# A change to a kernel

A Trainium2 kernel in Tile for eight cores. Each change is traced through the code before it is run; then its result is given, and at the end why.

## The inputs

From the reference program:

~~~python
kernel_name = 'mk_perceiver_d1_seqx_r4_2c4d3d'
~~~

The reference program's inputs, by name, type and shape, before any split over the cores:

~~~text
x: bfloat16 [32, 64, 256]
ctx_1024: bfloat16 [32, 1601, 256]
fside_1x16xSxS2_0: bfloat16 [1, 16, 64, 1601]
L0_xattn_wq: bfloat16 [256, 16, 16]
L0_xattn_bq: bfloat16 [16, 16]
L0_xattn_wk: bfloat16 [256, 16, 16]
L0_xattn_bk: bfloat16 [16, 16]
L0_xattn_wv: bfloat16 [256, 16, 16]
L0_xattn_bv: bfloat16 [16, 16]
L0_xattn_wo: bfloat16 [16, 16, 256]
L0_xattn_bo: bfloat16 [256]
L0_attn_Wq: bfloat16 [256, 2048]
L0_attn_Wk: bfloat16 [256, 256]
L0_attn_Wv: bfloat16 [256, 256]
L0_attn_Wg: bfloat16 [256, 96]
L0_attn_Wo: bfloat16 [2048, 256]
L0_ffn_W_router: bfloat16 [256, 8]
L0_ffn_b_router: bfloat16 [8]
L0_ffn_W1: bfloat16 [8, 256, 1024]
L0_ffn_b1: bfloat16 [8, 1024]
L0_ffn_W2: bfloat16 [8, 1024, 256]
L0_ffn_b2: bfloat16 [8, 256]
~~~

## The kernel

This version passes the check below. Lines that stand in the diff are not repeated here, as marked.

~~~python
# ... lines 1 to 3 stand in the diff
BF = mybir.dt.bfloat16
F32 = mybir.dt.float32
ACT = mybir.ActivationFunctionType
ALU = mybir.AluOpType
AX = mybir.AxisListType
NB = 4
S = 64
D = 256
LK = 1601
# ... lines 13 to 18 stand in the diff
def _constants():
    ident = np.eye(128, dtype=np.float32)
    r = np.arange(128)
    qmask = np.stack([((r % 64) // 16 == hh) * 0.25 for hh in range(4)], 1)
    em = np.stack([((r // 16) % 2 == e) * 1.0 for e in range(2)], 1)
    tail = (r >= 128 - (LK - 1536)).astype(np.float32)[:, None]
    key, b = r % 64, r // 64
    q = np.arange(64)
    cm = np.zeros((128, 2, 64), np.float32)
    for bb in range(2):
        cm[:, bb, :] = (b[:, None] == bb) & (q[None, :] >= key[:, None])
    mean = np.stack([(b == bb) / 64.0 for bb in range(2)], 1)
    sel = np.zeros((128, 2, 2, 128), np.float32)
    for bb in range(2):
        for rr in range(2):
            sel[63 + 64 * bb, bb, rr, 64 * rr : 64 * rr + 64] = 1.0
    cols = np.concatenate([qmask, em, tail], 1).astype(np.float32)
    big = np.concatenate(
        [ident, cm.reshape(128, -1), mean, sel.reshape(128, -1)], 1
    ).astype(ml_dtypes.bfloat16)
    return cols, big
def kernel(tc, ins, outs):
    nc = tc.nc
    PE, ACTE, DVE, POOL, SP = nc.tensor, nc.scalar, nc.vector, nc.gpsimd, nc.sync
    out = outs[0]
    x_d = ins["x"].rearrange("b s d -> (b s) d")
    ctx_d = ins["ctx_1024"]
    bias_d = ins["fside_1x16xSxS2_0"].rearrange("o h q k -> (o h q) k")
# ... lines 47 to 71 stand in the diff
            return t
# ... lines 73 to 150 stand in the diff
            for t in range(2):
                PE.transpose(tp[:, t, :], xn[:, 128 * t : 128 * t + 128], ident)
            r = wp.tile([128, 2, 128], BF, name=name, tag="xnT")
# ... lines 154 to 160 stand in the diff
            xnT = to_T(xn, "xn1T")
            for c in range(2):
                qp = ppt([128, 128])
                for t in range(2):
                    PE.matmul(qp[:], lhsT=wq[:, t, c], rhs=xnT[:, t, :], start=t == 0, stop=t == 1)
                for hh in range(4):
                    DVE.tensor_scalar(
                        Qb[:, c, 2 * h : 2 * h + 2, hh, :],
# ... lines 169 to 184 stand in the diff
                    kp = ppt([128, 512])
                    for t in range(2):
                        PE.matmul(
                            kp[:, :n], lhsT=wk[:, t, c], rhs=cT[:, t, n0 : n0 + n],
# ... lines 189 to 194 stand in the diff
                    for j in range(m):
                        for t in range(2):
                            PE.matmul(
# ... lines 198 to 238 stand in the diff
            DVE.tensor_tensor(tt[:], av[:, 0], rs[:], ALU.mult)
            for a in range(2):
# ... lines 241 to 264 stand in the diff
                    for r in range(2):
                        PE.matmul(kp[64 * r : 64 * r + 64, v, :], lhsT=aWk[:, t, 64 * v : 64 * v + 64],
# ... lines 267 to 272 stand in the diff
            for t in range(2):
                PE.matmul(vp[:, 256:352], lhsT=xT[:, t, :], rhs=aWg[:, t, :], start=t == 0, stop=t == 1)
            Vx = wp.tile([128, 4, 65], BF, name="aVx", tag="aVx")
            DVE.memset(Vx[:, :, 64:65], 1.0)
            DVE.tensor_copy(Vx[:, :, 0:64], vp[:, 0:256].rearrange("p (v d) -> p v d", v=4))
            ez = wp.tile([128, 96], F32, name="ez", tag="ez")
            ACTE.activation(ez[:], vp[:, 256:352], ACT.Exp, scale=-1.0)
            DVE.tensor_scalar(ez[:], ez[:], 1.0, None, ALU.add)
            gt = wp.tile([128, 96], F32, name="gt", tag="gt")
            DVE.reciprocal(gt[:], ez[:])
            g3 = gt[:].rearrange("p (h j) -> p h j", j=3)
            gs = wp.tile([128, 32], F32, name="gs", tag="gs")
# ... lines 285 to 335 stand in the diff
                for r in range(2):
                    PE.matmul(vmp[64 * r : 64 * r + 64, v, :], lhsT=Vx[:, v, 0:64], rhs=meanc,
                              start=True, stop=True)
            gcp = cp_[:, 16:48].rearrange("p (b m) -> p b m", b=2)
            for b in range(2):
                for r in range(2):
                    PE.matmul(gcp[:, b], lhsT=selc[:, b, r, :], rhs=gc[:, :, r],
                              start=r == 0, stop=r == 1)
            vm = wp.tile([128, 4, 2], F32, name="vm", tag="vm")
            DVE.tensor_copy(vm[:], vmp)
            cv = wp.tile([128, 16, 2], F32, name="cv", tag="cv")
            for b in range(2):
# ... lines 348 to 379 stand in the diff
            top = wp.tile([128, 8], F32, name="top", tag="top")
            DVE.max(top[:], lgt[:])
            dl = wp.tile([128, 8], F32, name="dl", tag="dl")
            DVE.tensor_scalar(dl[:], lgt[:], top[:, 0:1], None, ALU.subtract)
            ex = wp.tile([128, 8], F32, name="ex", tag="ex")
            ACTE.activation(ex[:], dl[:], ACT.Exp)
            wm = wp.tile([128, 8], F32, name="wm", tag="wm")
            ws = wp.tile([128, 1], F32, name="ws", tag="ws")
            DVE.scalar_tensor_tensor(wm[:], lgt[:], top[:, 1:2], ex[:], ALU.is_ge, ALU.mult,
                                     accum_out=ws[:])
            wr = wp.tile([128, 1], F32, name="wr", tag="wr")
            DVE.reciprocal(wr[:], ws[:])
# ... lines 392 to 437 stand in the diff
            inc = cc.remote_dma_broadcast_einops(
                every[:], fin[:].rearrange("p h d -> p (h d)"), remote_sem=recv, repeat="R p f -> S p R f")
            cc.wait_inc(recv, inc, acquire=[every[:]])
        out_v = out.rearrange("b s d -> (b s) d").rearrange("(r h p) d -> p r h d", r=8, h=2)
        for h in range(2):
            SP.dma_start(out=out_v[:, :, h, :], in_=every[:].rearrange("p r (h d) -> p r h d", h=2)[:, :, h, :])
~~~

## The check

Each version is built for the chip and then run in the instruction-level simulator with its race detector on. The run must end, and the outputs must be finite and agree with the reference within bounds. A version can fail by a data race, a semaphore race, a deadlock, NaN or inf, wrong values, a read of memory that it has not written, or a refusal by the build. The simulator fills memory that was never written with NaN and refuses most reads of bytes that still belong to an earlier tile. Tile gives a tile its slot at its first write; tiles of one tag take their slots in the order in which the code first writes them, while other ready work may be reordered; a deadlock over slots is found when the kernel is built. The race detector takes semaphore waits and drains, with what follows from them, as order. Queue order serves between TensorE's matmuls and transposes, except in the row-tile case below; on another engine it does not order a compute instruction's write after an earlier compute instruction's read, whatever the distance. It also counts as data races, when nothing orders them, two engines on one PSUM bank and 32-partition quadrant, reads included; two matmuls from different row tiles of one tiling mode into one bank and quadrant; and two Pool instructions in which different Q7 cores both read or both write the same 16 partitions, the cores being counted from each operand's start partition. A wait on an engine's compute instruction covers its earlier compute instructions. Most reads of SBUF or PSUM bytes last written under another tensor's name are refused, padding included.

## Change 1, to the kernel above

~~~diff
--- before.py
+++ after.py
@@ -1,3 +1,4 @@
+import contextlib
 import numpy as np
 import ml_dtypes
 from concourse import bass, mybir
@@ -13,6 +14,8 @@
 NKT = 13
 KEYS0 = [k * 128 for k in range(12)] + [LK - 128]
 EPS = 1e-5
+NRING = 5
+FILL = [1500] * 7 + [2000] * 7 + [4200] * 14
 def input_shard_spec():
     every = ("core_a", "core_b", "hbm")
     return {"x": (every, None, None), "ctx_1024": (every, None, None)}
@@ -47,25 +50,17 @@
     cols_np, big_np = _constants()
     cols_d = nc.inline_tensor(cols_np, name="kc_cols")
     big_d = nc.inline_tensor(big_np, name="kc_big")
-    import contextlib
     with contextlib.ExitStack() as st:
         cp = st.enter_context(tc.sbuf_pool(name="consts", bufs=1))
         wp = st.enter_context(tc.sbuf_pool(name="work", bufs=2))
         lgp = st.enter_context(tc.psum_pool(name="lgp", bufs=2))
         avp = st.enter_context(tc.psum_pool(name="avp", bufs=1))
         pp = st.enter_context(tc.psum_pool(name="pp", bufs=3))
+        st.enter_context(tc.manual_schedule(engines={mybir.EngineType.PE}))
         def ppt(shape, dt=F32):
             return pp.tile(shape, dt, name="pp_t", tag="pp")
-        x_sb = cp.tile([128, 2, D], BF, name="x_sb")
-        SP.dma_start(out=x_sb[:], in_=x_d.rearrange("(h p) d -> p h d", p=128))
-        big = cp.tile([128, big_np.shape[1]], BF, name="big")
-        SP.dma_start(out=big[:], in_=big_d[:, :])
-        cols = cp.tile([128, cols_np.shape[1]], F32, name="cols")
-        SP.dma_start(out=cols[:], in_=cols_d[:, :])
-        ident = big[:, 0:128]
-        cmask = big[:, 128:256].rearrange("p (b q) -> p b q", b=2)
-        meanc = big[:, 256:258]
-        selc = big[:, 258:770].rearrange("p (b r m) -> p b r m", b=2, r=2)
+        def wide(shape, dt=F32):
+            return lgp.tile(shape, dt, name="lg", tag="lg")
         def wload(name, ap, shape, eng=SP):
             t = cp.tile(shape, BF, name=name)
             eng.dma_start(out=t[:], in_=ap)
@@ -73,78 +68,94 @@
         def w2d(n):
             a = ins[n]
             return a.rearrange("d h k -> d (h k)") if len(a.shape) == 3 else a
-        def qk_load(name):
-            t = cp.tile([128, 2, 2, 128], BF, name=name)
-            v = w2d("L0_xattn_" + name).rearrange("(t p) (g c r) -> t c p g r", p=128, g=2, c=2)
-            for i in range(2):
-                for c in range(2):
-                    SP.dma_start(out=t[:, i, c, :].rearrange("p (g r) -> p g r", g=2), in_=v[i, c])
-            return t
-        wk = qk_load("wk")
+        def tpm(n):
+            return w2d(n).rearrange("(t p) m -> p t m", p=128)
         ctxT = {}
         def load_ctx(b):
             t = wp.tile([128, 2, NKT * 128], BF, name="ctxT", tag="ctxT")
             SP.dma_start_transpose(out=t[:, :, 0:1536], in_=ctx_d[b, 0:1536, :])
             SP.dma_start_transpose(out=t[:, :, 1536:1664], in_=ctx_d[b, LK - 128 : LK, :])
             ctxT[b] = t
+        big = cp.tile([128, big_np.shape[1]], BF, name="big")
+        x_sb = cp.tile([128, 2, D], BF, name="x_sb")
+        cols = cp.tile([128, cols_np.shape[1]], F32, name="cols")
+        eb = cp.tile([128, NKT, 1024], BF, name="eb", tag="eb")
+        wk0 = wload("wk0", tpm("L0_xattn_wk"), [128, 2, 256], ACTE)
+        ACTE.dma_start(out=x_sb[:], in_=x_d.rearrange("(h p) d -> p h d", p=128))
         load_ctx(0)
-        wq = qk_load("wq")
-        wv = wload("wv", w2d("L0_xattn_wv").rearrange("(t p) m -> p t m", p=128), [128, 2, 256])
+        ACTE.dma_start(out=big[:], in_=big_d[:, :])
+        wq0 = wload("wq0", tpm("L0_xattn_wq"), [128, 2, 256], ACTE)
+        ACTE.dma_start(out=cols[:], in_=cols_d[:, :])
+        ident = big[:, 0:128]
+        cmask = big[:, 128:256].rearrange("p (b q) -> p b q", b=2)
+        meanc = big[:, 256:258]
+        selc = big[:, 258:770].rearrange("p (b r m) -> p b r m", b=2, r=2)
         stage = cp.tile([70, 128], BF, name="stage")
-        SP.dma_start(out=stage[0:64, :], in_=ins["L0_ffn_b1"].rearrange("e (c p) -> (e c) p", p=128))
+        POOL.dma_start(out=stage[0:64, :], in_=ins["L0_ffn_b1"].rearrange("e (c p) -> (e c) p", p=128))
         for i, n in enumerate(("L0_xattn_bk", "L0_xattn_bq")):
             v = ins[n].rearrange("(g c h) k -> c g (h k)", g=2, c=2)
-            SP.dma_start(
+            POOL.dma_start(
                 out=stage[64 + 2 * i : 66 + 2 * i, :].rearrange("c (g r) -> c g r", g=2), in_=v
             )
-        SP.dma_start(out=stage[68:70, :], in_=ins["L0_xattn_bv"].rearrange("(a h) k -> a (h k)", a=2))
-        eb = cp.tile([128, NKT, 1024], BF, name="eb", tag="eb")
-        for k0 in (0, 384, 768, 1152):
-            SP.dma_start_transpose(
-                out=eb[:, k0 // 128 : k0 // 128 + 3, :], in_=bias_d[:, k0 : k0 + 384]
-            )
-            if k0 == 0:
-                load_ctx(1)
-        SP.dma_start_transpose(out=eb[:, 12:13, :], in_=bias_d[:, LK - 128 : LK])
+        POOL.dma_start(out=stage[68:70, :], in_=ins["L0_xattn_bv"].rearrange("(a h) k -> a (h k)", a=2))
+        wv = wload("wv", tpm("L0_xattn_wv"), [128, 2, 256], POOL)
+        def load_bias(k, n):
+            k0 = KEYS0[k]
+            SP.dma_start_transpose(out=eb[:, k : k + n, :], in_=bias_d[:, k0 : k0 + 128 * n])
+        load_bias(0, 2)
+        load_bias(2, 4)
+        load_ctx(1)
+        load_bias(6, 6)
+        load_bias(12, 1)
         wo = wload("wo", ins["L0_xattn_wo"].rearrange("(a h) k f -> (h k) a f", a=2), [128, 2, 256])
         bo = wload("bo", ins["L0_xattn_bo"].rearrange("(o f) -> o f", o=1), [1, 256])
-        aWk = wload("aWk", ins["L0_attn_Wk"].rearrange("(t p) m -> p t m", p=128), [128, 2, 256])
-        aWv = wload("aWv", ins["L0_attn_Wv"].rearrange("(t p) m -> p t m", p=128), [128, 2, 256])
-        aWg = wload("aWg", ins["L0_attn_Wg"].rearrange("(t p) m -> p t m", p=128), [128, 2, 96])
-        aWq = wload("aWq", ins["L0_attn_Wq"].rearrange("(t p) m -> p t m", p=128), [128, 2, 2048])
+        load_ctx(2)
+        aWk = wload("aWk", tpm("L0_attn_Wk"), [128, 2, 256])
+        aWv = wload("aWv", tpm("L0_attn_Wv"), [128, 2, 256])
+        aWg = wload("aWg", tpm("L0_attn_Wg"), [128, 2, 96])
+        aWq = wload("aWq", tpm("L0_attn_Wq"), [128, 2, 2048])
         aWo = wload("aWo", ins["L0_attn_Wo"].rearrange("(m p) f -> p m f", p=128), [128, 16, 256])
-        fWr = wload("fWr", ins["L0_ffn_W_router"].rearrange("(t p) m -> p t m", p=128), [128, 2, 8])
+        fWr = wload("fWr", tpm("L0_ffn_W_router"), [128, 2, 8])
         fbr = wload("fbr", ins["L0_ffn_b_router"].rearrange("(o f) -> o f", o=1), [1, 8])
         fb2 = wload("fb2", ins["L0_ffn_b2"][:, :], [8, 256])
-        load_ctx(2)
         load_ctx(3)
-        W1 = cp.tile([128, 8, 2, 1024], BF, name="W1")
-        W2 = cp.tile([128, 8, 8, 256], BF, name="W2")
-        w1_v = ins["L0_ffn_W1"].rearrange("e (t p) f -> p e t f", p=128)
-        w2_v = ins["L0_ffn_W2"].rearrange("e (c p) f -> p e c f", p=128)
-        for e in range(0, 8, 2):
-            SP.dma_start(out=W1[:, e : e + 2], in_=w1_v[:, e : e + 2])
-            SP.dma_start(out=W2[:, e : e + 2], in_=w2_v[:, e : e + 2])
+        w1_v = ins["L0_ffn_W1"].rearrange("e (t p) f -> e p t f", p=128)
+        w2_v = ins["L0_ffn_W2"].rearrange("e (c p) f -> e p c f", p=128)
+        Wt = {}
+        def load_expert(key, e):
+            w1 = wp.tile([128, 2, 1024], BF, name="W1", tag="W1", bufs=NRING)
+            w2 = wp.tile([128, 8, 256], BF, name="W2", tag="W2", bufs=NRING)
+            SP.dma_start(out=w1[:], in_=w1_v[e])
+            SP.dma_start(out=w2[:], in_=w2_v[e])
+            Wt[key] = (w1, w2)
+        for e in range(NRING):
+            load_expert((0, e), e)
         ones = cp.tile([128, 128], BF, name="ones")
         DVE.memset(ones[:], 1.0)
-        epsc = cp.tile([128, 1], F32, name="epsc")
-        DVE.memset(epsc[:], EPS)
-        stp = ppt([128, 70], BF)
-        PE.transpose(stp[:], stage[:], ident[0:70, 0:70])
+        epsc = cp.tile([128, 2], F32, name="epsc")
+        DVE.memset(epsc[:, 0:1], EPS)
+        DVE.memset(epsc[:, 1:2], -0.5)
+        wk = cp.tile([128, 2, 2, 128], BF, name="wk")
+        wq = cp.tile([128, 2, 2, 128], BF, name="wq")
+        for dst, src in ((wk, wk0), (wq, wq0)):
+            for t in range(2):
+                DVE.tensor_copy(
+                    dst[:, t].rearrange("p c (g r) -> p c g r", g=2),
+                    src[:, t].rearrange("p (g c r) -> p c g r", g=2, c=2))
         bcol = cp.tile([128, 70], F32, name="bcol")
-        DVE.tensor_copy(bcol[:], stp[:])
         b1c = lambda e, c: bcol[:, e * 8 + c : e * 8 + c + 1]
         bkc = lambda c: bcol[:, 64 + c : 65 + c]
         bqc = lambda c: bcol[:, 66 + c : 67 + c]
         bvc = lambda c: bcol[:, 68 + c : 69 + c]
+        tailm = cols[:, 6:7]
         def layernorm(xt, name):
             stt = wp.tile([128, 6], F32, name=name + "s", tag="ln_s")
             mv = wp.tile([128, 2], F32, name=name + "m", tag="ln_m")
             DVE.bn_stats(stt[:], xt)
             DVE.bn_aggr(mv[:], stt[:])
             ln = wp.tile([128, 2], F32, name=name + "l", tag="ln_l")
-            ACTE.activation(ln[:, 0:1], mv[:, 1:2], ACT.Ln, bias=epsc[:])
-            ACTE.activation(ln[:, 1:2], ln[:, 0:1], ACT.Exp, scale=-0.5)
+            POOL.tensor_tensor(ln[:, 0:1], mv[:, 1:2], epsc[:, 0:1], ALU.add)
+            POOL.tensor_tensor(ln[:, 1:2], ln[:, 0:1], epsc[:, 1:2], ALU.pow)
             return mv[:, 0:1], ln[:, 1:2]
         def to_T(xn, name):
             tp = ppt([128, 2, 128], BF)
@@ -154,7 +165,7 @@
             DVE.tensor_copy(r[:], tp[:])
             return r
         Qb = cp.tile([128, 2, 4, 4, 64], BF, name="Qb")
-        for h in range(2):
+        def queries(h):
             mean, rstd = layernorm(x_sb[:, h, :], "ln1")
             xn = wp.tile([128, D], BF, name="xn1", tag="xn")
             DVE.tensor_scalar(xn[:], x_sb[:, h, :], mean, rstd, ALU.subtract, ALU.mult)
@@ -169,16 +180,17 @@
                         qp[:].rearrange("p (b q) -> p b q", b=2),
                         bqc(c), cols[:, hh : hh + 1], ALU.add, ALU.mult,
                     )
-        tailm = cols[:, 6:7]
         def exp_bias(k):
             ACTE.activation(eb[:, k, :], eb[:, k, :], ACT.Exp)
             if k == NKT - 1:
                 DVE.tensor_scalar(eb[:, k, :], eb[:, k, :], tailm, None, ALU.mult)
-        ctxo = cp.tile([128, 2, NB, 64], BF, name="ctxo")
+        ctxo = cp.tile([128, 2, 2, NB, 64], BF, name="ctxo")
+        KTs, Vs = {}, {}
         def project(b):
             cT = ctxT[b]
-            KT = wp.tile([128, 2, NKT * 128], BF, name="KT", tag="KT")
-            V = wp.tile([128, NKT, 256], BF, name="V", tag="V")
+            KT = wp.tile([128, 2, NKT * 128], BF, name="KT", tag="KT", bufs=3)
+            V = wp.tile([128, NKT, 256], BF, name="V", tag="V", bufs=3)
+            KTs[b], Vs[b] = KT, V
             for n0 in range(0, NKT * 128, 512):
                 n = min(512, NKT * 128 - n0)
                 for c in range(2):
@@ -189,6 +201,7 @@
                             start=t == 0, stop=t == 1,
                         )
                     DVE.tensor_scalar(KT[:, c, n0 : n0 + n], kp[:, :n], bkc(c), None, ALU.add)
+                    yield n
                 for k in range(n0 // 128, (n0 + n) // 128, 2):
                     m = min(2, NKT - k)
                     vp = ppt([128, 2, 256])
@@ -198,41 +211,50 @@
                                 vp[:, j, :], lhsT=cT[:, t, (k + j) * 128 : (k + j + 1) * 128],
                                 rhs=wv[:, t, :], start=t == 0, stop=t == 1,
                             )
-                    DVE.tensor_copy(V[:, k : k + m, :], vp[:, :m, :])
-            return KT, V
-        def xattn(b, KT, V):
-            av = avp.tile([128, 2, 2, 2, 64], F32, name="av", tag="av")
-            for k in range(NKT):
-                if b == 0:
-                    exp_bias(k)
-                lg = lgp.tile([128, 2, 512], F32, name="lg", tag="lg")
-                for c in range(2):
-                    for g in range(2):
-                        PE.matmul(
-                            lg[:, g, 256 * c : 256 * c + 256],
-                            lhsT=KT[64 * g : 64 * g + 64, c, k * 128 : k * 128 + 128],
-                            rhs=Qb[64 * g : 64 * g + 64, c, b, :, :],
-                            start=True, stop=True,
-                        )
-                E_t = wp.tile([128, 1024], BF, name="E_t", tag="E", bufs=3)
-                ACTE.activation(E_t[:], lg[:].rearrange("p a n -> p (a n)"), ACT.Exp)
-                P_t = E_t[:].rearrange("p (a i n) -> p a i n", a=2, i=4)
-                eng = POOL if k % 4 == 3 else DVE
-                eng.tensor_tensor(E_t[:], E_t[:], eb[:, k, :], ALU.mult)
-                for a in range(2):
-                    for i in range(4):
-                        PE.matmul(
-                            av[32 * i : 32 * i + 32, 0, a],
-                            lhsT=V[:, k, (4 * a + i) * 32 : (4 * a + i) * 32 + 32],
-                            rhs=P_t[:, a, i, :],
-                            start=(k == 0 and a == 0), stop=k == NKT - 1, skip_group_check=True,
-                        )
+                    if (k // 2) % 2:
+                        ACTE.activation(V[:, k : k + m, :], vp[:, :m, :], ACT.Copy)
+                    else:
+                        DVE.tensor_copy(V[:, k : k + m, :], vp[:, :m, :])
+                    yield 256 * m
+        def logits(b, k):
+            KT = KTs[b]
+            lg = wide([128, 2, 512])
+            for c in range(2):
+                for g in range(2):
+                    PE.matmul(
+                        lg[:, g, 256 * c : 256 * c + 256],
+                        lhsT=KT[64 * g : 64 * g + 64, c, k * 128 : k * 128 + 128],
+                        rhs=Qb[64 * g : 64 * g + 64, c, b, :, :],
+                        start=True, stop=True,
+                    )
+            E_t = wp.tile([128, 1024], BF, name="E_t", tag="E", bufs=4)
+            ACTE.activation(E_t[:], lg[:].rearrange("p a n -> p (a n)"), ACT.Exp)
+            eng = POOL if k % 4 == 2 else DVE
+            eng.tensor_tensor(E_t[:], E_t[:], eb[:, k, :], ALU.mult)
+            return E_t
+        avs = {}
+        def weighted(b, k, E_t):
+            V = Vs[b]
+            P_t = E_t[:].rearrange("p (a i n) -> p a i n", a=2, i=4)
+            if k == 0:
+                avs[b] = avp.tile([128, 2, 2, 2, 64], F32, name="av", tag="av")
+            av = avs[b]
+            for a in range(2):
                 for i in range(4):
                     PE.matmul(
-                        av[32 * i : 32 * i + 32, 1],
-                        lhsT=ones[:, 0:32], rhs=P_t[:, :, i, :],
-                        start=False, stop=k == NKT - 1, skip_group_check=True,
+                        av[32 * i : 32 * i + 32, 0, a],
+                        lhsT=V[:, k, (4 * a + i) * 32 : (4 * a + i) * 32 + 32],
+                        rhs=P_t[:, a, i, :],
+                        start=(k == 0 and a == 0), stop=k == NKT - 1, skip_group_check=True,
                     )
+            for i in range(4):
+                PE.matmul(
+                    av[32 * i : 32 * i + 32, 1],
+                    lhsT=ones[:, 0:32], rhs=P_t[:, :, i, :],
+                    start=False, stop=k == NKT - 1, skip_group_check=True,
+                )
+            if k < NKT - 1:
+                return
             rs = wp.tile([128, 2, 2, 64], F32, name="rs", tag="rs", bufs=1)
             DVE.reciprocal(rs[:], av[:, 1])
             tt = wp.tile([128, 2, 2, 64], F32, name="tt", tag="tt", bufs=1)
@@ -241,24 +263,30 @@
                 u = wp.tile([128, 64], F32, name="u", tag="u")
                 DVE.tensor_scalar(u[:], tt[:, a, 1, :], cols[:, 5:6], bvc(a), ALU.mult, ALU.add)
                 DVE.scalar_tensor_tensor(
-                    ctxo[:, a, b, :], tt[:, a, 0, :], cols[:, 4:5], u[:], ALU.mult, ALU.add
+                    u[:], tt[:, a, 0, :], cols[:, 4:5], u[:], ALU.mult, ALU.add
                 )
+                DVE.tensor_copy(ctxo[:, 0, a, b, :], u[:])
+                DVE.tensor_tensor(ctxo[:, 1, a, b, :], u[:], ctxo[:, 0, a, b, :], ALU.subtract)
         x1 = cp.tile([128, 2, D], F32, name="x1")
-        def xout(h):
+        x2 = cp.tile([128, 2, D], F32, name="x2")
+        def attn(h, big_psum):
+            alloc = wide if big_psum else ppt
+            U = 2 if big_psum else 1
             op = ppt([128, 256])
             for a in range(2):
-                PE.matmul(
-                    op[:], lhsT=ctxo[:, a, 2 * h : 2 * h + 2, :].rearrange("p b q -> p (b q)"),
-                    rhs=wo[:, a, :], start=a == 0, stop=False,
-                )
+                for j in range(2):
+                    PE.matmul(
+                        op[:], lhsT=ctxo[:, j, a, 2 * h : 2 * h + 2, :].rearrange("p b q -> p (b q)"),
+                        rhs=wo[:, a, :], start=a == 0 and j == 0, stop=False,
+                    )
             PE.matmul(op[:], lhsT=ones[0:1, :], rhs=bo[:], start=False, stop=True)
             DVE.tensor_tensor(x1[:, h, :], op[:], x_sb[:, h, :], ALU.add)
-        x2 = cp.tile([128, 2, D], F32, name="x2")
-        def attn(h):
             mean, rstd = layernorm(x1[:, h, :], "ln2")
             xn = wp.tile([128, D], BF, name="xn2", tag="xn")
             DVE.tensor_scalar(xn[:], x1[:, h, :], mean, rstd, ALU.subtract, ALU.mult)
+            yield 1280
             xT = to_T(xn, "xn2T")
+            yield 256
             kp = ppt([128, 4, 128])
             for v in range(4):
                 for t in range(2):
@@ -267,6 +295,7 @@
                                   rhs=xT[:, t, :], start=t == 0, stop=t == 1)
             kT = wp.tile([128, 4, 128], BF, name="akT", tag="akT")
             DVE.tensor_copy(kT[:], kp[:])
+            yield 1024
             vp = ppt([128, 512])
             for t in range(2):
                 PE.matmul(vp[:, 0:256], lhsT=xT[:, t, :], rhs=aWv[:, t, :], start=t == 0, stop=t == 1)
@@ -285,51 +314,70 @@
             DVE.tensor_tensor(gs[:], g3[:, :, 1], g3[:, :, 2], ALU.add)
             gc = wp.tile([128, 16, 2], BF, name="gc", tag="gc")
             DVE.tensor_copy(gc[:].rearrange("p m r -> p (m r)"), g3[:, :, 0])
+            yield 700
             qT = wp.tile([128, 16, 128], BF, name="aqT", tag="aqT", bufs=1)
-            for m0 in range(0, 16, 4):
-                qp = ppt([128, 4, 128])
-                for i in range(4):
+            for m0 in range(0, 16, 4 * U):
+                qp = alloc([128, 4 * U, 128])
+                for i in range(4 * U):
                     for t in range(2):
                         PE.matmul(qp[:, i, :], lhsT=aWq[:, t, 128 * (m0 + i) : 128 * (m0 + i) + 128],
                                   rhs=xT[:, t, :], start=t == 0, stop=t == 1)
-                if m0 % 8:
-                    ACTE.activation(qT[:, m0 : m0 + 4, :], qp[:], ACT.Copy, scale=0.125)
-                else:
-                    DVE.tensor_scalar(qT[:, m0 : m0 + 4, :], qp[:], 0.125, None, ALU.mult)
+                for j in range(U):
+                    s_ = slice(m0 + 4 * j, m0 + 4 * j + 4)
+                    if (m0 // 4 + j) % 2:
+                        ACTE.activation(qT[:, s_, :], qp[:, 4 * j : 4 * j + 4], ACT.Copy, scale=0.125)
+                    else:
+                        DVE.tensor_scalar(qT[:, s_, :], qp[:, 4 * j : 4 * j + 4], 0.125, None, ALU.mult)
+                yield 1024 * U
             pT = wp.tile([128, 4, 8, 2, 64], BF, name="apT", tag="apT", bufs=1)
+            def scores(sc, c, r):
+                for v in (2 * c, 2 * c + 1):
+                    for b in range(2):
+                        PE.matmul(
+                            sc[64 * b : 64 * b + 64, 256 * (v % 2) : 256 * (v % 2) + 256],
+                            lhsT=kT[64 * r : 64 * r + 64, v, 64 * b : 64 * b + 64],
+                            rhs=qT[64 * r : 64 * r + 64, 4 * v : 4 * v + 4, 64 * b : 64 * b + 64],
+                            start=True, stop=True,
+                        )
             for c in range(2):
-                for r in range(2):
-                    sc = ppt([128, 512])
-                    for v in (2 * c, 2 * c + 1):
-                        for b in range(2):
-                            PE.matmul(
-                                sc[64 * b : 64 * b + 64, 256 * (v % 2) : 256 * (v % 2) + 256],
-                                lhsT=kT[64 * r : 64 * r + 64, v, 64 * b : 64 * b + 64],
-                                rhs=qT[64 * r : 64 * r + 64, 4 * v : 4 * v + 4, 64 * b : 64 * b + 64],
-                                start=True, stop=True,
-                            )
-                    es = wp.tile([128, 8, 64], BF, name="es", tag="es")
-                    ACTE.activation(es[:].rearrange("p i q -> p (i q)"), sc[:], ACT.Exp)
+                for r0 in range(0, 2, U):
+                    sc = alloc([128, U, 512])
+                    for r in range(U):
+                        scores(sc[:, r], c, r0 + r)
+                    es = wp.tile([128, 8 * U, 64], BF, name="es", tag="es", bufs=1)
+                    ACTE.activation(es[:].rearrange("p i q -> p (i q)"),
+                                    sc[:].rearrange("p u n -> p (u n)"), ACT.Exp)
                     for b in range(2):
                         DVE.tensor_tensor(
-                            pT[:, 2 * c + r, :, b, :], es[:],
-                            cmask[:, b, :].unsqueeze(1).to_broadcast([128, 8, 64]), ALU.mult)
+                            pT[:, 2 * c + r0 : 2 * c + r0 + U, :, b, :],
+                            es[:].rearrange("p (u i) q -> p u i q", u=U),
+                            cmask[:, b, :].unsqueeze(1).unsqueeze(1).to_broadcast([128, U, 8, 64]),
+                            ALU.mult)
+                    yield 600 * U
             on = wp.tile([128, 32, 64], BF, name="aon", tag="aon", bufs=1)
-            for n0 in range(0, 32, 7):
-                m = min(7, 32 - n0)
-                ap = ppt([128, 7, 65])
-                for j in range(m):
+            n0 = 0
+            while n0 < 32:
+                ap = alloc([128, U, 512])
+                m_all = min(7 * U, 32 - n0)
+                for j in range(m_all):
                     v, i, r = (n0 + j) // 8, (n0 + j) % 8 // 2, (n0 + j) % 2
                     PE.matmul(
-                        ap[:, j, :],
+                        ap[:, j // 7, 65 * (j % 7) : 65 * (j % 7) + 65],
                         lhsT=pT[:, v // 2 * 2 + r, 4 * (v % 2) + i].rearrange("p b q -> p (b q)"),
                         rhs=Vx[:, v, :], start=True, stop=True)
-                f = wp.tile([128, 7], F32, name="af", tag="af")
-                DVE.reciprocal(f[:, :m], ap[:, :m, 64])
-                DVE.tensor_tensor(f[:, :m], f[:, :m], gs[:, n0 : n0 + m], ALU.mult)
-                DVE.tensor_tensor(
-                    on[:, n0 : n0 + m, :], ap[:, :m, 0:64],
-                    f[:, :m].unsqueeze(2).to_broadcast([128, m, 64]), ALU.mult)
+                for u in range(U):
+                    m = min(7, 32 - n0 - 7 * u)
+                    if m <= 0:
+                        continue
+                    av_ = ap[:, u, 0 : 65 * m].rearrange("p (j d) -> p j d", d=65)
+                    f = wp.tile([128, 7], F32, name="af", tag="af")
+                    DVE.reciprocal(f[:, :m], av_[:, :, 64])
+                    DVE.tensor_tensor(f[:, :m], f[:, :m], gs[:, n0 + 7 * u : n0 + 7 * u + m], ALU.mult)
+                    DVE.tensor_tensor(
+                        on[:, n0 + 7 * u : n0 + 7 * u + m, :], av_[:, :, 0:64],
+                        f[:, :m].unsqueeze(2).to_broadcast([128, m, 64]), ALU.mult)
+                n0 += 7 * U
+                yield 460 * U
             cp_ = ppt([128, 64])
             vmp = cp_[:, 0:8].rearrange("p (v b) -> p v b", v=4)
             for v in range(4):
@@ -348,32 +396,46 @@
                 DVE.tensor_tensor(cv[:, :, b].rearrange("p (v i) -> p v i", v=4),
                                   gcp[:, b].rearrange("p (v i) -> p v i", v=4),
                                   vm[:, :, b : b + 1].to_broadcast([128, 4, 4]), ALU.mult)
-            oT = wp.tile([128, 16, 128], BF, name="aoT", tag="aqT", bufs=1)
+            yield 600
+            oT = wp.tile([128, 16, 128], BF, name="aoT", tag="aoT", bufs=1)
             for n0 in (0, 8):
-                tp = ppt([128, 8, 128], BF)
+                tp = alloc([128, 8, 128], BF)
                 for j in range(8):
                     n = 2 * (n0 + j)
                     PE.transpose(tp[:, j, :], on[:, n : n + 2, :].rearrange("p a d -> p (a d)"), ident)
                 if n0:
-                    ACTE.activation(oT[:, n0 : n0 + 8, :], tp[:], ACT.Copy)
+                    ACTE.activation(oT[:, n0 : n0 + 8, :], tp[:, 0:8], ACT.Copy)
                 else:
-                    DVE.tensor_copy(oT[:, n0 : n0 + 8, :], tp[:])
+                    DVE.tensor_copy(oT[:, n0 : n0 + 8, :], tp[:, 0:8])
                 oe = oT[:, n0 : n0 + 8, :].rearrange("p n (b q) -> p n b q", b=2)[:, :, :, 63]
                 DVE.tensor_tensor(oe, oe, cv[:, n0 : n0 + 8, :], ALU.add)
+                yield 1024
             op = ppt([128, 256])
-            for n in range(16):
-                PE.matmul(op[:], lhsT=oT[:, n, :], rhs=aWo[:, n, :],
-                          start=n == 0, stop=n == 15)
+            for n0 in (0, 8):
+                for n in range(n0, n0 + 8):
+                    PE.matmul(op[:], lhsT=oT[:, n, :], rhs=aWo[:, n, :],
+                              start=n == 0, stop=n == 15)
+                yield 2048
             DVE.tensor_tensor(x2[:, h, :], op[:], x1[:, h, :], ALU.add)
         fin = cp.tile([128, 2, D], BF, name="fin")
-        def ffn(h):
+        def ffn(h, big_psum, experts):
+            alloc = wide if big_psum else ppt
+            U = 2 if big_psum else 1
             mean, rstd = layernorm(x2[:, h, :], "ln3")
-            xn = wp.tile([128, D], BF, name="xn3", tag="xn")
+            xn = wp.tile([128, D], F32, name="xn3", tag="xn3", bufs=1)
             DVE.tensor_scalar(xn[:], x2[:, h, :], mean, rstd, ALU.subtract, ALU.mult)
-            xT = to_T(xn, "xn3T")
+            xh = wp.tile([128, D], BF, name="xn3h", tag="xn")
+            DVE.tensor_copy(xh[:], xn[:])
+            xl = wp.tile([128, D], BF, name="xn3l", tag="xnl", bufs=1)
+            DVE.tensor_tensor(xl[:], xn[:], xh[:], ALU.subtract)
+            yield 0
+            xT = to_T(xh, "xn3T")
+            xTl = to_T(xl, "xn3Tl")
+            yield 512
             rp = ppt([128, 8])
-            for t in range(2):
-                PE.matmul(rp[:], lhsT=xT[:, t, :], rhs=fWr[:, t, :], start=t == 0, stop=False)
+            for j, xx in enumerate((xT, xTl)):
+                for t in range(2):
+                    PE.matmul(rp[:], lhsT=xx[:, t, :], rhs=fWr[:, t, :], start=t == 0 and j == 0, stop=False)
             PE.matmul(rp[:], lhsT=ones[0:1, :], rhs=fbr[:], start=False, stop=True)
             lgt = wp.tile([128, 8], F32, name="lgt", tag="lgt")
             DVE.tensor_copy(lgt[:], rp[:])
@@ -392,46 +454,119 @@
             DVE.tensor_scalar(wm[:], wm[:], wr[:], None, ALU.mult)
             wb = wp.tile([128, 8], BF, name="wb", tag="wb")
             DVE.tensor_copy(wb[:], wm[:])
-            wtp = ppt([8, 128], BF)
-            PE.transpose(wtp[:], wb[:], ident)
-            wT = wp.tile([8, 128], BF, name="wT", tag="wT")
-            DVE.tensor_copy(wT[:], wtp[:])
-            b2p = ppt([128, 256])
-            PE.matmul(b2p[:], lhsT=wT[:], rhs=fb2[:], start=True, stop=True)
-            acc = wp.tile([128, D], F32, name="acc0", tag="acc")
-            DVE.tensor_tensor(acc[:], b2p[:], x2[:, h, :], ALU.add)
-            for e in range(8):
+            state = {"acc": x2[:, h, :]}
+            def accumulate(yp, scal, last):
+                if last:
+                    dst = fin[:, h, :]
+                else:
+                    t = wp.tile([128, D], F32, name="acc", tag="acc")
+                    dst = t[:]
+                if scal is None:
+                    DVE.tensor_tensor(dst, yp[:], state["acc"], ALU.add)
+                else:
+                    DVE.scalar_tensor_tensor(dst, yp[:], scal, state["acc"], ALU.mult, ALU.add)
+                state["acc"] = dst
+            def second(e, hT, last):
+                w2 = Wt[(h, e)][1]
+                yp = ppt([128, 256])
+                for c in range(8):
+                    PE.matmul(yp[:], lhsT=hT[:, c, :], rhs=w2[:, c, :], start=c == 0, stop=c == 7)
+                accumulate(yp, wm[:, e : e + 1], last)
+            prev = None
+            for n, e in enumerate(experts):
+                w1 = Wt[(h, e)][0]
                 hT = wp.tile([128, 8, 128], BF, name="hT", tag="hT")
-                for c0 in (0, 4):
-                    hp = ppt([128, 4, 128])
-                    for c in range(4):
+                for c0 in range(0, 8, 4 * U):
+                    hp = alloc([128, 4 * U, 128])
+                    for c in range(4 * U):
                         for t in range(2):
                             PE.matmul(
-                                hp[:, c, :], lhsT=W1[:, e, t, (c0 + c) * 128 : (c0 + c + 1) * 128],
+                                hp[:, c, :], lhsT=w1[:, t, (c0 + c) * 128 : (c0 + c + 1) * 128],
                                 rhs=xT[:, t, :], start=t == 0, stop=t == 1)
                         if c % 2:
                             ACTE.activation(hT[:, c0 + c, :], hp[:, c, :], ACT.Relu, bias=b1c(e, c0 + c))
                         else:
                             DVE.tensor_scalar(hT[:, c0 + c, :], hp[:, c, :], b1c(e, c0 + c), 0.0,
                                               ALU.add, ALU.max)
-                yp = ppt([128, 256])
-                for c in range(8):
-                    PE.matmul(yp[:], lhsT=hT[:, c, :], rhs=W2[:, e, c, :], start=c == 0, stop=c == 7)
-                if e < 7:
-                    acc2 = wp.tile([128, D], F32, name="acc1", tag="acc")
-                    dst = acc2[:]
-                else:
-                    acc2, dst = None, fin[:, h, :]
-                DVE.scalar_tensor_tensor(dst, yp[:], wm[:, e : e + 1], acc[:], ALU.mult, ALU.add)
-                acc = acc2
-        for h in range(2):
-            for b in (2 * h, 2 * h + 1):
-                KT, V = project(b)
-                xattn(b, KT, V)
-            xout(h)
-            attn(h)
-        for h in range(2):
-            ffn(h)
+                    yield 1024 * U
+                if n == 1:
+                    wtp = ppt([8, 128], BF)
+                    PE.transpose(wtp[:], wb[:], ident)
+                    wT = wp.tile([8, 128], BF, name="wT", tag="wT")
+                    DVE.tensor_copy(wT[:], wtp[:])
+                if n == 2:
+                    b2p = ppt([128, 256])
+                    PE.matmul(b2p[:], lhsT=wT[:], rhs=fb2[:], start=True, stop=True)
+                    accumulate(b2p, None, False)
+                if prev is not None:
+                    second(*prev, False)
+                    yield 2048
+                prev = (e, hT)
+                nxt = NEXT_LOAD.get((h, n))
+                if nxt is not None:
+                    load_expert(*nxt)
+            second(*prev, True)
+            yield 2048
+        def drain(g):
+            for _ in g:
+                pass
+        def pull(g, cols_):
+            got = 0
+            while g is not None and got < cols_:
+                n = next(g, None)
+                if n is None:
+                    return False
+                got += n
+            return True
+        def constants():
+            stp = ppt([128, 70], BF)
+            PE.transpose(stp[:], stage[:], ident[0:70, 0:70])
+            DVE.tensor_copy(bcol[:], stp[:])
+        constants()
+        queries(0)
+        p0 = project(0)
+        pull(p0, 2048)
+        queries(1)
+        NEXT_LOAD = {}
+        for n in range(8):
+            nx = n + NRING - 1
+            if n >= 1 and nx < 8:
+                NEXT_LOAD[(0, n)] = ((0, nx), nx)
+        order1 = [(i + 8 - NRING) % 8 for i in range(8)]
+        def chain(*gs):
+            for g in gs:
+                yield from g()
+        fill = chain(lambda: project(1), lambda: project(2), lambda: project(3),
+                     lambda: attn(0, False), lambda: ffn(0, False, list(range(8))))
+        steps = []
+        for b in range(NB):
+            for k0 in range(0, NKT, 2):
+                steps.append((b, list(range(k0, min(NKT, k0 + 2)))))
+        for k in range(2):
+            exp_bias(k)
+        drain(p0)
+        pend = None
+        for s_, (b, ks) in enumerate(steps):
+            Es = [(b, k, logits(b, k)) for k in ks]
+            if b == 0:
+                for k in ks:
+                    if k + 2 < NKT:
+                        exp_bias(k + 2)
+            if pend:
+                for p in pend:
+                    weighted(*p)
+            pend = Es
+            if FILL[s_]:
+                pull(fill, FILL[s_])
+        for p in pend:
+            weighted(*p)
+        drain(fill)
+        for e in range(8):
+            Wt[(1, e)] = Wt[(0, e)]
+        drain(attn(1, True))
+        for n in range(8 - NRING):
+            NEXT_LOAD[(1, n + 1)] = ((1, n), n)
+        drain(ffn(1, True, order1))
         every = cp.tile([128, 8, 2 * D], BF, name="every", tag="eb")
         with tc.collective(replica_groups=[list(range(8))], shared_outs=[every[:]], sems=1) as cc:
             (recv,) = cc.sems
~~~

### Trace

1. The hunks, in order.
 - Imports: `contextlib` moves to the top of the file.
 - Constants: `NRING = 5`, and `FILL` with 28 entries.
 - Context: `manual_schedule` for PE, so PE runs in the code's order. `wide` allocates from tag `lg` (2 slots of 2 banks).
 - Loads are spread over ACTE, POOL and SP. `wk`/`wq` are now copied by DVE from `wk0`/`wq0`. The expert weights become rings `W1`/`W2` of 5.
 - `layernorm`: add and pow on POOL against `epsc[128,2]`.
 - `queries(h)` replaces a loop. `project` becomes a generator, with KT and V at 3 slots. `xattn` is split into `logits` and `weighted`. `E` has 4 slots.
 - `ctxo` gains a high/low axis. `xout` is merged into `attn`, a generator with `U` banks.
 - `ffn`: split router input, expert order, ring reloads.
 - Driver: `fill = chain(project 1, 2, 3, attn 0, ffn 0)`, pulled by `FILL[s_]` once per step.

2. SBUF space in bytes per partition, each tile rounded to 32. Consts: big 1568, x_sb 1024, cols 32, eb 26624, wk0/wq0/wv 3072, stage 256, wo 1024, bo 512, aWk/aWv 2048, aWg 384, aWq/aWo 16384, fWr/fbr/fb2 576, ones 256, epsc 32, wk/wq 2048, bcol 288, Qb 4096, ctxo 2048, x1/x2 4096, fin 1024, in all 67392. Work: ctxT 13312, rings 40960, KT/V 39936, E 8192, ln 192, xn/xnT 2048, rs/tt 2048, u 512, akT 2048, aVx 1088, ez/gt 1536, gs/gc 384, aqT 4096, apT 8192, es 2048, aon 4096, af/vm 128, cv 256, aoT 4096, xn3/xnl 1536, router smalls 512, wT 512, acc 2048, hT 4096, in all 143872. The total is 211264. The Trainium skill's SBUF page gives about 208 KiB usable, which is 212992. It fits with about 1,600 to spare.

3. PSUM: `lgp` takes 2 x 2 banks, `avp` 1, `pp` 3, so 8 in all. `wide([128, 8, 128])` in F32 is 4096 bytes, two banks; `ppt([128, 4, 128])` is one. In `scores`, row tile `64 * r` writes `sc[:, r]` when U is 2, so the two row tiles use separate banks; when U is 1 they use separate tiles. No bank conflict appears there.

4. The weight ring. `load_expert((0, e), e)` fills slots 0 to 4. In `ffn(0)`, n=1 loads expert 5 after `second(*prev, False)` for expert 0 has been emitted; n=2 loads 6 over 1; n=3 loads 7 over 2. Experts 3 to 7 then remain. `order1` is 3,4,5,6,7,0,1,2. In `ffn(1)`, n=1 loads expert 0 over expert 3, whose `second` has just been emitted; experts 1 and 2 follow at n=2 and n=3, before their use at n=6 and n=7. `Wt[(1, 0)]` is replaced by `Wt[key] = (w1, w2)` before it is read. The ring closes.

5. Can E or lg lock PE in its fixed order? PE order is logits(s), weighted(s-1), fill, logits(s+1). E has 4 slots: the exp of step s+1 needs the slots of step s-1, whose `weighted` calls come before logits(s+1). lg slots are freed by the exps of the step before. No cycle.

6. KT and V with 3 slots: `project(3)` needs the slots of batch 0. The last reader is `weighted(0, 12, ...)`, emitted at step 7, because step 6 holds k=12 and its entries wait in `pend`. The step where `project(3)` starts follows from the pull counts, so those are run next.

7. The yields of `project`. For n0 = 0, 512 and 1024: `yield n` twice with 512, then `yield 256 * m` twice with 512, so 4 yields of 512 each. For n0 = 1536: 128, 128 and 256. One projection sums to 6656 over 15 yields, and three to 19968.

8. The pulls by hand; `pull` stops once `got >= cols_`.
 - Steps 0 to 3 (1500): 3 yields of 512 each, 12 yields, so `project(1)` lacks only its 512-column tail.
 - Step 4: tail 512, then two yields of `project(2)`, 1536.
 - Steps 5 and 6: `project(2)` stands at 5, then 8 of its 512s.
 - Step 7 (2000): four more, 12.
 - Step 8: tail 512, then three of `project(3)`, 2048.
 - Steps 9 and 10: 7, then 11.
 - Step 11: the twelfth, 512, and the tail, 512, so `got` is 1024, below 2000.
 `project(3)` starts at step 8, after step 7, so the question of step 6 closes.

9. At step 11 the `while` continues and `next(g, None)` leaves `project(3)`; `chain` goes on to `attn(0, False)`. Its code up to `yield 1280` is emitted there. Its first matmuls read
 `lhsT=ctxo[:, j, a, 2 * h : 2 * h + 2, :]`
 with h=0, which is batches 0 and 1.

10. Who has written batch 1 of `ctxo` by then? The only writers are `DVE.tensor_copy(ctxo[:, 0, a, b, :], u[:])` and the `subtract` after it, both behind `if k < NKT - 1: return`. Batch 0 was emitted at step 7. Batch 1's steps are 7 to 13, two keys a step: step 11 holds k=8 and 9, step 13 holds k=12. `weighted(1, 12, ...)` is emitted from `pend` at step 14. Thus the matmul reads `ctxo[..., 1, :]` three steps before its writers appear in the code.

11. Can the build reorder this into the right order? Dependences are recorded in the order of the code, so the read sees no earlier writer of those bytes, and the later copy becomes a write after that read and waits for it. PE moreover is on a manual schedule. The read precedes the write on every schedule.

12. What do the bytes hold? `ctxo` is a `consts` tile with one slot and its own tag, written nowhere earlier for b=1. They were never written, and the simulator's fill there is NaN. Could the overshoot have been misjudged? The budgets up to step 13 are 10500 + 14000 = 24500 against 19968 of projection work, so `attn(0)` must start before step 14 whatever the rounding.

13. Remaining places. `attn(0)`'s inputs `wo`, `bo` and `aWk` are loaded earlier on SP. `load_ctx(2)` and `load_ctx(3)` wait for projections 0 and 1, which need nothing behind them on SP. The POOL add and pow operate on SBUF operands, and the Trainium skill does not say whether pow is refused on that engine; no printed line refuses it. `epsc` is written by two memsets before `queries(0)`. `hT` with 2 slots holds `prev` and the current tile, which suffices.

14. Weighing. The space, ring and slot questions close. The read of `ctxo` batch 1 by `attn(0)` at step 11, ahead of its writers at step 14, is certain on every schedule. The forecast is a failure by a read of memory that was never written; its symptom may also be named as the NaN that this memory holds.

Verdict before the run: it reads memory that it has not written, or goes out of bounds (chance of passing: 4 in 100).

### Result

The version read memory that it had not written, or went out of bounds.

~~~text
concourse.bass_interp.WorkerFailure: Worker process crashed during simulation: 1 (exit code 1), 2 (exit code 1), 3 (exit code 1), 4 (exit code 1), 5 (exit code 1), 6 (exit code 1), 7 (exit code 1), 8 (exit code 1)
Worker 1 raised RuntimeError: Attempt to read data for sbuf tensor ctxo_198 (id: 44) accessed memory that's partially uninitialized
(The other workers' errors are in this exception's `raised`, and on stderr.)
~~~

## Trying a fix

Step 10 found it: the message's `ctxo_198` (id 44) is partially uninitialized because `attn(0)` starts at step 11, while batch 1's writers follow at step 14. One `fill` chain allows this. A repair must hold `attn(0)` behind `weighted(1, 12, ...)`; switching chains there needs no count tuning.

~~~diff
--- before.py
+++ after.py
@@ -537,6 +537,6 @@
             for g in gs:
                 yield from g()
-        fill = chain(lambda: project(1), lambda: project(2), lambda: project(3),
-                     lambda: attn(0, False), lambda: ffn(0, False, list(range(8))))
+        fill = chain(lambda: project(1), lambda: project(2), lambda: project(3))
+        late = chain(lambda: attn(0, False), lambda: ffn(0, False, list(range(8))))
         steps = []
         for b in range(NB):
@@ -557,4 +557,7 @@
                     weighted(*p)
             pend = Es
+            if b == 2 and ks[0] == 0:
+                drain(fill)
+                fill = late
             if FILL[s_]:
                 pull(fill, FILL[s_])
~~~

The switch follows the `weighted` calls of step 14, so both batches of `ctxo` have writers first. Projections 2 and 3 still end before steps 14 and 21. The late chain yields 52080 columns, under its 58800, and the last `drain` covers any rest. No tile or wait on a slot is added. The remaining risk is a race or a wrong value in `attn` or `ffn`, which the first fault hid. Chance of passing: 84 in 100.

The patched version passed the check.

The run confirms that the split chain ends the uninitialized read, and that no second fault that the check reports lay behind it; the patched version was not run on a chip. The patch cures the fault, since `attn(0)` now follows its writers. It gives up the filling of steps 12 and 13, and part of 11. `drain(fill)` at step 14 does nothing with this `FILL`, and it stands after `logits(2, ...)`, so projections 1 and 2 still meet their first logits by budget alone.

## Why change 1 failed

The deciding rule is from the code: a generator's emission order is the program order that dependences are drawn from. A column budget adds no dependence, and PE follows the code's order under `manual_schedule`. In the original kernel `xout(h)` followed both `xattn` calls, so both batches had their writers first.

A chip would be harmed: the matmuls would take whatever bytes lie in SBUF, and the dependence drawn from the code's order only holds the later write behind them.

The trace in hindsight. The forecast was right, by the right cause. Steps 8 to 10 decided it, and they hold. The recount of the yields, the pulls and the SBUF total agrees. The result settles step 14's doubt about the symptom: the refused read came first, not NaN in an output. It also settles that the kernel builds, so the about 1,600 spare bytes of step 2 and the POOL `pow` left open in step 13 were not refused by the build. The patched version's pass shows that neither they nor the ring of step 4 hid a fault that the check reports.

To carry over. When work is interleaved through a generator paced by column budgets, run the pulls by hand and check that each consumer, in the chain or in the foreground, is emitted after the code that writes its input. A budget is not a dependence.
